# A change to a kernel

A Trainium2 kernel in raw Bass. Each change is traced through the code before it is run; then its result is given, and at the end why.

## The inputs

The reference program's inputs, by name, type and shape:

~~~text
x: float32 [8, 512, 256]
ctx_1024: float32 [8, 512, 256]
mask_BxS2_bf1: bool [8, 512]
L0_attn_W_q: float32 [256, 256]
L0_attn_W_k: float32 [256, 256]
L0_attn_W_v: float32 [256, 256]
L0_attn_W_g: float32 [256, 256]
L0_attn_W_o: float32 [256, 256]
L0_attn_log_decay: float32 [256]
L0_xattn_Wq: float32 [256, 1024]
L0_xattn_bq: float32 [1024]
L0_xattn_Wk: float32 [256, 1024]
L0_xattn_bk: float32 [1024]
L0_xattn_Wv: float32 [256, 1024]
L0_xattn_bv: float32 [1024]
L0_xattn_Wo: float32 [1024, 256]
L0_xattn_bo: float32 [256]
L0_ffn_fast_b: float32 [16, 16]
L0_ffn_w_fc: float32 [1024, 256]
L0_ffn_w_proj: float32 [256, 1024]
L0_ffn_u: float32 [1024, 16]
L0_ffn_v: float32 [16, 256]
L0_ffn_gate: float32 []
~~~

## The kernel

This version passes the check below. Parts that the changes do not touch are left out, as marked.

~~~python
from contextlib import ExitStack
import concourse.bass as bass
from concourse import mybir
ACT = mybir.ActivationFunctionType
ALU = mybir.AluOpType
AX = mybir.AxisListType
F32 = mybir.dt.float32
F32R = mybir.dt.float32r
BF16 = mybir.dt.bfloat16
U8 = mybir.dt.uint8
P = 128
B, T, D = 8, 512, 256
DK = D // P
NT = T // P
CHUNK = 32
HEADS, DH = 16, 64
HD = HEADS * DH
PAIRS = HEADS // 2
HALF = PAIRS // 2
HID = 1024
HK = HID // P
# ... lines 22 to 24 left out
LOWEST = -3e38
SCALE = DH ** -0.5
def split_matmul(pe, out, terms):
    n = len(terms)
    for i, (lh, ll, rh, rl) in enumerate(terms):
        pe.matmul(out, lh, rh, start=(i == 0), stop=False)
        pe.matmul(out, lh, rl, start=False, stop=False)
        mm = pe.matmul(out, ll, rh, start=False, stop=(i == n - 1))
    return mm
def full_matmul(pe, out, terms):
    for i, (l, r) in enumerate(terms):
        mm = pe.matmul(out, l, r, start=(i == 0), stop=(i == len(terms) - 1))
    return mm
def f32(ap):
    return ap.bitcast(F32)
# ... lines 40 to 46 left out
def decoder_layer(nc, a, out):
    x1_dram = nc.dram_tensor("x1_scratch", [D, B * T], F32, kind="Internal").ap()
    y2_dram = nc.dram_tensor("y2_scratch", [D, B * T], F32, kind="Internal").ap()
    with ExitStack() as whole:
        def sb(ctx, name, shape, dt):
            return ctx.enter_context(nc.sbuf_tensor(name, shape, dt))
        def sem(name):
            return whole.enter_context(nc.semaphore(name))
# ... lines 55 to 66 left out
        ps = whole.enter_context(nc.psum_tensor("ps", [P, 8, T], F32))
# ... lines 68 to 70 left out
        with ExitStack() as attention:
# ... lines 72 to 75 left out
            c["wo"] = sb(attention, "wo", [P, PAIRS, D], F32)
            with ExitStack() as ctx:
                la = linear_attention_phase(block, ctx, sb, sem, a, c, ps, x1_dram)
            with ExitStack() as ctx:
                ca = cross_attention_phase(block, ctx, sb, sem, a, c, ps, x1_dram, y2_dram, la, f)
        ffn_phase(block, f, ca, c, sem, y2_dram, out)
class Tail:
    pass
class FeedForward:
    RH = 4
    def __init__(self, ctx, sb, named_sem, c, ps):
        def sem(name):
            return named_sem("c_" + name)
        def sems(*names):
            return [sem(n) for n in names]
        self.c = c
# ... lines 92 to 100 stand in the diff
        self.sq2_sum, self.sq3_sum = (sb(ctx, n, [P, T], F32) for n in ("sq2_sum", "sq3_sum"))
        self.x_hi, self.x_lo = (sb(ctx, "cx_" + n, [P, 2, DK, T], F32R) for n in ("hi", "lo"))
        self.dev3, self.x3 = (sb(ctx, n, [P, DK, T], F32) for n in ("dev3", "x3"))
        self.est3, self.inv3, self.rs3 = (sb(ctx, n + "3", [P, T], F32) for n in ("est", "inv", "rs"))
        sb(ctx, "attention_tail", [P, 18 * T], F32)
# ... lines 106 to 111 stand in the diff
            "sq2_out", "sq2_sum_out", "var2_ps", "est2_out", "rs2_out", "x2_out", "x_split")
        self.h_ps, self.relu_out, self.hi_out, self.rr_out, self.lo_out, self.p_ps, self.y3_out = sems(
            "h_ps", "relu_out", "hi_out", "rr_out", "lo_out", "p_ps", "y3_out")
        self.HIDDEN = [ps[:, i, :] for i in (5, 6, 1, 2)]
# ... lines 116 to 122 stand in the diff
        for k in range(DK):
            act.activation(self.w_hi[:, k], self.c["wfc"][:, k], ACT.Copy).then_inc(self.w_round, 1)
    def weights_lo(self, dve, k):
        dve.wait_ge(self.w_round, k + 1)
        dve.tensor_tensor(self.w_lo[:, k], self.c["wfc"][:, k], f32(self.w_hi[:, k]), ALU.subtract).then_inc(
            self.w_split, 1)
    def ternary(self, pool):
        pool.tensor_copy(self.tern[:], self.c["tern"][:]).then_inc(self.tern_out, 1)
    def norm2_square(self, act, b, par):
        if par:
            act.wait_ge(self.y_in[1], 8 * (b - 1) + 16)
        else:
            act.wait_ge(self.y_in[0], 8 * b + 16)
        if not (isinstance(b, int) and b == 0):
            act.wait_ge(self.sq2_sum_out, b)
        act.activation(self.sq2[:], self.y2[:, par], ACT.Square).then_inc(self.sq2_out, 1)
    def norm_root(self, act, stat, norm, var_ps, est_out, rs_out, b, first):
        est, inv = norm
        act.wait_ge(var_ps, b + 1)
        if not first:
            act.wait_ge(rs_out, 2 * b)
        act.activation(inv[:], stat, ACT.Ln, bias=self.c["eps"][:, 0:1]).then_inc(est_out, 1)
        act.wait_ge(est_out, 3 * b + 1)
# ... lines 146 to 151 stand in the diff
        dve.wait_ge(self.sq2_out, b + 1)
        if not first:
            dve.wait_ge(self.var2_ps, b)
        dve.tensor_tensor(self.sq2_sum[:], self.sq2[:, 0], self.sq2[:, 1], ALU.add).then_inc(self.sq2_sum_out, 1)
    def var2_first(self, pe):
        pe.wait_ge(self.sq2_sum_out, 1)
        pe.matmul(self.STAT2_FIRST, self.c["mean_w"][:], self.sq2_sum[:], start=True, stop=True).then_inc(
            self.var2_ps, 1)
    def inverse_root(self, dve, stat, norm, est_out, rs_out, b):
        est, inv, rs = norm
        dve.wait_ge(est_out, 3 * b + 3)
        dve.scalar_tensor_tensor(out=rs[:], in0=stat, scalar=self.c["eps"][:, 0:1], in1=inv[:], op0=ALU.add,
                                 op1=ALU.mult).then_inc(rs_out, 1)
        dve.wait_ge(rs_out, 2 * b + 1)
# ... lines 166 to 184 stand in the diff
    la = Tail()
    wfc = sb(ctx, "wfc_raw", [P, DK, HID], F32)
# ... lines 187 to 198 left out
    w_hi["WoT"] = sb(ctx, "WoT_l0_hi", [P, DK, D], F32R)
    w_lo["WoT"] = sb(ctx, "WoT_l0_lo", [P, DK, D], F32R)
# ... lines 201 to 206 left out
    v = sb(ctx, "v_tok", [P, NT, D], F32)
# ... lines 208 to 235 left out
    v_ps, v_out, s_ps, s_out = sem("v_ps"), sem("v_out"), sem("s_ps"), sem("s_out")
    o_ps, gate_used, og_split = sem("o_ps"), sem("gate_used"), sem("og_split")
    y_ps, y_out = sem("y_ps"), sem("y_out")
    y_sum_out, sq_sum_out = sem("y_sum_out"), sem("sq_sum_out")
    mean_ps, dev_out, sq_out, var_ps = sem("mean_ps"), sem("dev_out"), sem("sq_out"), sem("var_ps")
    est_out, rs_out, x1_out, stored = sem("est_out"), sem("rs_out"), sem("x1_out"), sem("stored")
# ... lines 242 to 246 left out
    QO, G, VY, S, ST = ps[:, 0:2, :], ps[:, 2:4, :], ps[:, 4:6, :], ps[:, 6, :], ps[:, 7, :]
# ... lines 248 to 288 left out
        la.store_last = store_last
    @block.gpsimd
    def _(pool):
# ... lines 292 to 312 left out
        for k in range(DK):
            rows = slice(k * HK // DK, (k + 1) * HK // DK)
# ... lines 315 to 318 left out
    def _(act):
# ... lines 320 to 337 left out
        def values(b):
            for n in range(2):
                act.wait_ge(v_ps, 2 * b + n + 1)
                act.activation(v[:, 2 * n:2 * n + 2], VY[:, n].rearrange("p (t n) -> p t n", n=D),
                               ACT.Copy).then_inc(v_out, 1)
            if not (isinstance(b, int) and b == 0):
                act.preload_act_table_set("natural_log_exp_and_others")
# ... lines 345 to 369 left out
        la.square_last = lambda: square(B - 1)
        la.deviation_last = lambda: deviation(B - 1)
    @block.vector
    def _(dve):
# ... lines 374 to 424 left out
        def sum_squares(b):
            dve.wait_ge(sq_out, b + 1)
            dve.wait_ge(mean_ps, b + 1)
            dve.tensor_tensor(tile_sum[:], sq[:, 0], sq[:, 1], ALU.add).then_inc(sq_sum_out, 1)
        def subtract_mean(b):
            dve.wait_ge(mean_ps, b + 1)
            dve.wait_ge(y_out, 2 * b + 2)
            if not (isinstance(b, int) and b == 0):
                dve.wait_ge(x1_out, b)
            mean = ST.rearrange("p (o t) -> p o t", o=1).to_broadcast([P, DK, T])
            dve.tensor_tensor(dev[:], y[:], mean, ALU.subtract).then_inc(dev_out, 1)
# ... lines 436 to 442 left out
        def normalise(b):
            dve.wait_ge(est_out, 3 * b + 3)
            if not (isinstance(b, int) and b == 0):
                dve.wait_ge(x1_out, b)
            dve.scalar_tensor_tensor(out=rs[:], in0=ST, scalar=c["eps"][:, 0:1], in1=inv[:], op0=ALU.add,
                                     op1=ALU.mult).then_inc(rs_out, 1)
            dve.wait_ge(rs_out, 2 * b + 1)
            dve.scalar_tensor_tensor(out=rs[:], in0=rs[:], scalar=-3.0, in1=est[:], op0=ALU.add,
                                     op1=ALU.mult).then_inc(rs_out, 1)
            dve.wait_ge(rs_out, 2 * b + 2)
            if not (isinstance(b, int) and b == 0):
                dve.wait_ge(stored, 16 * b)
            dve.scalar_tensor_tensor(out=x1[:], in0=dev[:], scalar=-0.5,
                                     in1=rs[:].rearrange("p (o t) -> p o t", o=1).to_broadcast([P, DK, T]),
                                     op0=ALU.mult, op1=ALU.mult).then_inc(x1_out, 1)
# ... lines 458 to 486 left out
        def compare_out(k):
            rows = slice(k * HK // DK, (k + 1) * HK // DK)
# ... lines 489 to 492 left out
            dve.scalar_tensor_tensor(out=wpr[:, rows], in0=bounds, scalar=-0.5, in1=wpr[:, rows],
                                     op0=ALU.mult, op1=ALU.is_gt).then_inc(f_below, 1)
        def step(b, par, last):
# ... lines 496 to 506 left out
            if not last:
                normalise(b - 1)
# ... lines 509 to 515 left out
        dve.tensor_tensor(scale[:], wabs[:, 0], wabs[:, 1], ALU.add).then_inc(f_sum, 1)
        gated(0)
        dve.wait_ge(f_mid_ps, 1)
        dve.tensor_copy(mid[:], ST[0:RANK, 0:D]).then_inc(f_mid, 1)
        dve.wait_ge(f_abs, 2)
        dve.tensor_reduce(psc[:], wabs[:].rearrange("p k (j n) -> p n (k j)", n=D), AX.X, ALU.add).then_inc(f_sum, 1)
        for b in range(1, B):
# ... lines 523 to 532 stand in the diff
        pe.wait_ge(qk_in, 32)
        for m in range(DK):
            mm = full_matmul(pe, ps[:, 0, m * D:(m + 1) * D],
                             [(raw["Wq"][:, k, m * P:(m + 1) * P], raw["Wk"][:, k, :]) for k in range(DK)])
        mm.then_inc(m_ps, 1)
        def project(bank, w, r_hi, r_lo, m):
            return split_matmul(pe, bank, [(w_hi[w][:, k, m * P:(m + 1) * P], w_lo[w][:, k, m * P:(m + 1) * P],
                                            r_hi[:, k], r_lo[:, k]) for k in range(DK)])
        def queries(b, par):
            if not (isinstance(b, int) and b == 0):
                pe.wait_ge(gate_used, b)
            for m in range(DK):
                project(QO[:, m], "M", x_hi[:, par], x_lo[:, par], m).then_inc(qm_ps, 1)
        def outputs(b):
            pe.wait_ge(og_split, 2 * b + 2)
            pe.wait_ge(v_out, 2 * b + 2)
            for m in range(DK):
                project(VY[:, m], "WoT", og_hi, og_lo, m).then_inc(y_ps, 1)
        def gates(b, par):
            pe.wait_ge(x_split, 2 * b + 2)
            if not (isinstance(b, int) and b == 0):
                pe.wait_ge(g_out, b)
            for m in range(DK):
                mm = project(G[:, m], "WgT", x_hi[:, par], x_lo[:, par], m)
            mm.then_inc(g_ps, 1)
# ... lines 558 to 565 left out
        def values(b, par, tiles):
            if not (isinstance(b, int) and b == 0):
                pe.wait_ge(y_out, 2 * b)
            vb = VY.rearrange("p a (t n) -> p (a t) n", n=D)
            for t in tiles:
                mm = full_matmul(pe, vb[:, t], [(x[:, par, k, t * P:(t + 1) * P], wv[:, k, :]) for k in range(DK)])
                if t % 2:
                    mm.then_inc(v_ps, 1)
        def scores(b, par):
# ... lines 575 to 577 left out
            for t in range(NT):
                tok = slice(t * P, (t + 1) * P)
                mm = full_matmul(pe, S[:, tok], [(x[:, par, k, tok], qm[:, k, tok]) for k in range(DK)])
            mm.then_inc(s_ps, 1)
        def attend(b):
            pe.wait_ge(s_out, b + 1)
            pe.wait_ge(v_out, 2 * b + 2)
            for m in range(DK):
                for t in range(NT):
                    mm = pe.matmul(QO[:, m, t * P:(t + 1) * P], v[:, t, m * P:(m + 1) * P], s[:, t],
# ... lines 588 to 597 left out
        def step(b, par):
# ... lines 599 to 614 left out
        def scale_means():
# ... lines 616 to 621 left out
            for m in range(DK):
                mm = pe.matmul(S[:, D + 2 * m:D + 2 * m + 2], psc[:, m * P:(m + 1) * P], c["ones_w"][:, 0:2],
                               start=True, stop=True)
            mm.then_inc(f_ps, 1)
        def low_rank(k):
            pe.wait_ge(v_out, 2 * k + 6)
            for n in range(2):
                mm = pe.matmul(VY[:, n], mid[:, k * P:(k + 1) * P], uT[:, n * T:(n + 1) * T], start=True, stop=True)
# ... lines 630 to 639 left out
        la.outputs_last = lambda: outputs(B - 1)
        la.mean_last = lambda: mean(B - 1)
        la.variance_last = lambda: variance(B - 1)
    la.raw_in, la.vec_in, la.f_step, la.stored, la.stage_split = raw_in, vec_in, f_step, stored, stage_split
    la.qm_ps, la.g_out, la.s_out, la.gate_used, la.y_out, la.rs_out = qm_ps, g_out, s_out, gate_used, y_out, rs_out
    return la
def cross_attention_phase(block, ctx, sb, named_sem, a, c, ps, x1_dram, y2_dram, la, f):
    def sem(name):
        return named_sem("b_" + name)
    ca = Tail()
# ... lines 650 to 653 left out
    wo_hi, wo_lo = (sb(ctx, "wo_" + n, [P, PAIRS, D], F32R) for n in ("hi", "lo"))
# ... lines 655 to 659 left out
    junk = sb(ctx, "junk", [P, 2, 2, T], BF16)
# ... lines 661 to 663 left out
    q_hi, q_lo, k_hi, k_lo = (sb(ctx, n, [P, 2, T], F32R) for n in ("q_hi", "q_lo", "k_hi", "k_lo"))
    mask_u8 = sb(ctx, "mask_u8", [P, T], U8)
    mask = sb(ctx, "mask", [P, T], F32)
    mcol_u8 = sb(ctx, "mcol_u8", [P, NT], U8)
    mcol = sb(ctx, "mcol", [P, NT], F32)
    nmx = sb(ctx, "nmx", [P, NT, P], F32R)
    ones_r = sb(ctx, "ones_r", [P, P], F32R)
    wo = c["wo"]
    wo_sum, bo = sb(ctx, "wo_sum", [P, PAIRS], F32), sb(ctx, "bo_centred", [P, DK], F32)
    x_in, ctx_in, mask_in, mcol_in, res_in = (sem(n) for n in ("x_in", "ctx_in", "mask_in", "mcol_in", "res_in"))
    consts, mask_done, mcol_out = sem("consts"), sem("mask_done"), sem("mcol_out")
    x_rounded, x_split, c_rounded, c_split = sem("x_rounded"), sem("x_split"), sem("c_rounded"), sem("c_split")
    q_ps, q_hi_out, q_lo_out = sem("q_ps"), sem("q_hi_out"), sem("q_lo_out")
    k_ps, k_hi_out, k_lo_out = sem("k_ps"), sem("k_hi_out"), sem("k_lo_out")
    smax_ps, nm_out, row_ps, row_out = sem("smax_ps"), sem("nm_out"), sem("row_ps"), sem("row_out")
    st_ps, exp_out, pv_ps, pvc_out, acc_out = sem("st_ps"), sem("exp_out"), sem("pv_ps"), sem("pvc_out"), sem("acc_out")
    den_ps, log_out, recip0_out = sem("den_ps"), sem("log_out"), sem("recip0_out")
    wo_split = sem("wo_split")
    wo_centred, bo_ps, bo_centred = sem("wo_centred"), sem("bo_ps"), sem("bo_centred")
    newton, norm_out, att_hi_out, att_out = sem("newton"), sem("norm_out"), sem("att_hi_out"), sem("att_out")
    v_ps, v_out, o_ps, o_out, stored = sem("v_ps"), sem("v_out"), sem("o_ps"), sem("o_out"), sem("stored")
    OWN = (slice(0, DH), slice(DH, P))
# ... lines 686 to 691 stand in the diff
    def per_pair(b, p):
        return b * PAIRS + p
    @block.sync
    def _(sp):
        def load_masks(b):
            sp.dma_start(mask_u8[:], row_of(a["mask"], b).partition_broadcast(P)).then_inc(mask_in, 16)
            cols = a["mask_cols"][b] if isinstance(b, int) else \
                a["mask_cols"][bass.ds(b, 1)].rearrange("b p k -> (b p) k")
            sp.dma_start(mcol_u8[:], cols).then_inc(mcol_in, 16)
        def next_load(b):
# ... lines 702 to 705 left out
            sp.wait_ge(mask_done, b)
# ... lines 707 to 733 left out
    def _(pool):
        def add_key_tiles(g, par, kt, first):
            total = acc[:, par]
            pool.wait_ge(exp_out, 4 * g + kt + 1)
            if kt == 1:
                if not first:
                    pool.wait_ge(den_ps, g - 1)
                pool.tensor_tensor(total, prob[:, 0], prob[:, 1], ALU.add).then_inc(acc_out, 1)
            else:
                pool.wait_ge(acc_out, 3 * g + kt - 1)
                pool.tensor_tensor(total, total, prob[:, kt], ALU.add).then_inc(acc_out, 1)
        def split_x(b):
            pool.wait_ge(x_rounded, b + 1)
            pool.tensor_tensor(x_lo[:], raw_x, f32(x_hi[:]), ALU.subtract).then_inc(x_split, 1)
# ... lines 748 to 759 stand in the diff
                add_key_tiles(g, p % 2, 1, first and p < 2)
                if p == PAIRS - 2 and not last:
                    split_x(b + 1)
                add_key_tiles(g, p % 2, 2, False)
# ... lines 764 to 769 stand in the diff
        pool.memset(f32(nmx[:]), 0.0).then_inc(consts, 1)
        pool.memset(f32(ones_r[:]), 1.0).then_inc(consts, 1)
        pool.wait_ge(la.raw_in, 32)
        pool.tensor_copy(c_hi[:], raw_c).then_inc(c_rounded, 1)
# ... lines 774 to 780 stand in the diff
        batch(B - 1, False, True)
    @block.scalar
    def _(act):
# ... lines 784 to 793 left out
        def values_copied(g, par, first):
# ... lines 795 to 797 left out
            act.activation(pvc[:, par], PV, ACT.Copy).then_inc(pvc_out, 1)
# ... lines 799 to 815 left out
        def keys_hi(g, p, bank=KEY):
            act.wait_ge(k_ps, g + 1)
            act.activation(k_hi[:, p % 2], bank, ACT.Identity, bias=c["bk"][:, p:p + 1]).then_inc(k_hi_out, 1)
        def queries_hi(g, p, bank=QUERY):
            act.wait_ge(q_ps, g + 1)
            act.activation(q_hi[:, p % 2], bank, ACT.Identity, bias=c["bq"][:, p:p + 1]).then_inc(q_hi_out, 1)
        def values_out(b, tiles):
            for i in tiles:
                kt, n = divmod(i, 2)
                act.wait_ge(v_ps, 8 * b + i + 1)
                act.activation(v[:, kt, n * T:(n + 1) * T], VAL[i % 2], ACT.Copy).then_inc(v_out, 1)
        def round_x(b):
            act.wait_ge(x_in, 16 * b)
            act.wait_ge(q_ps, PAIRS * b)
            act.activation(x_hi[:], raw_x, ACT.Copy).then_inc(x_rounded, 1)
        def round_c(b):
            act.wait_ge(ctx_in, 16 * b)
            act.wait_ge(k_ps, PAIRS * b)
            act.activation(c_hi[:], raw_c, ACT.Copy).then_inc(c_rounded, 1)
        def batch(b, first, last):
            for p in range(PAIRS):
                g = per_pair(b, p)
                head = first and p == 0
                nxt = not (last and p == PAIRS - 1)
                nxt2 = not (last and p >= PAIRS - 2)
                p2 = (p + 2) % PAIRS
                for i in range(NT):
                    exps(b, g, i, head)
                if p == PAIRS - 2 and not last:
# ... lines 845 to 850 stand in the diff
                    reciprocal_estimate(g - 1, first and p == 1)
                values_copied(g, p % 2, first and p < 2)
# ... lines 853 to 855 left out
                    act.wait_ge(la.stored, 16 * B)
                if p > 0:
# ... lines 858 to 865 stand in the diff
                        round_c(b + 1)
                    queries_hi(g + 2, p2)
                if p == PAIRS - 1 and not last:
                    act.wait_ge(pv_ps, PAIRS * (b + 1))
                    values_out(b + 1, range(2 * NT))
        act.wait_ge(la.vec_in, 16 * 5)
        act.wait_ge(la.f_step, 3 * DK + DK)
        for g in range(2):
            keys_hi(g, g, FIRST_KEY[g])
        for g in range(2):
            queries_hi(g, g, FIRST_QUERY[g])
# ... lines 877 to 886 left out
        def last_reciprocal():
            reciprocal_estimate(PAIRS * B - 1, False)
        def last_attended():
            attended_hi(B - 1, PAIRS * B - 1, PAIRS - 1, False)
        ca.last_reciprocal_estimate, ca.last_attended_hi = last_reciprocal, last_attended
    @block.vector
    def _(dve):
        tiles_scored = dve.alloc_register("tiles_scored")
        def prepare_mask(b, first):
            dve.wait_ge(mask_in, 16 * b + 16)
            if not first:
                dve.wait_ge(nm_out, 8 * PAIRS * b)
            dve.tensor_scalar(mask[:], mask_u8[:], 1.0, -MASKED, ALU.subtract, ALU.mult).then_inc(mask_done, 1)
        def prepare_mask_columns(b, first):
# ... lines 901 to 903 left out
            dve.tensor_scalar(mcol[:], mcol_u8[:], 1.0, -MASKED, ALU.subtract, ALU.mult).then_inc(mcol_out, 1)
        def negated_maxima(b, g, p):
            if p == 0:
                dve.wait_ge(mask_done, b + 1)
            for t in range(NT):
                if isinstance(b, int):
                    dve.wait_ge(smax_ps, NT * g + t + 1)
                else:
                    dve.wait_ge(smax_ps, tiles_scored)
                    dve.reg_add(tiles_scored, tiles_scored, 1)
# ... lines 914 to 919 stand in the diff
            dve.wait_ge(newton, 2 * g + 1)
            dve.scalar_tensor_tensor(out=DEN, in0=DEN, scalar=2.0, in1=recip0[:], op0=ALU.subtract,
                                     op1=ALU.mult).then_inc(newton, 1)
        def normalise(g, p):
            dve.wait_ge(newton, 2 * g + 2)
            dve.wait_ge(pvc_out, g + 1)
            dve.scalar_tensor_tensor(out=DEN, in0=pvc[:, p % 2], scalar=-1.0, in1=DEN, op0=ALU.mult,
                                     op1=ALU.mult).then_inc(norm_out, 1)
        def attended_lo(g, p):
            dve.wait_ge(att_hi_out, g + 1)
            dve.scalar_tensor_tensor(out=att_lo[:, p % HALF], in0=DEN, scalar=c["bv"][:, p:p + 1],
                                     in1=f32(att_hi[:, p % HALF]), op0=ALU.add, op1=ALU.subtract).then_inc(att_out, 1)
        def keys_lo(g, p, bank=KEY):
            dve.wait_ge(k_hi_out, g + 1)
            dve.scalar_tensor_tensor(out=k_lo[:, p % 2], in0=bank, scalar=c["bk"][:, p:p + 1],
                                     in1=f32(k_hi[:, p % 2]), op0=ALU.add, op1=ALU.subtract).then_inc(k_lo_out, 1)
        def queries_lo(g, p, bank=QUERY):
            dve.wait_ge(q_hi_out, g + 1)
            dve.scalar_tensor_tensor(out=q_lo[:, p % 2], in0=bank, scalar=c["bq"][:, p:p + 1],
                                     in1=f32(q_hi[:, p % 2]), op0=ALU.add, op1=ALU.subtract).then_inc(q_lo_out, 1)
        def projected_out(b, half, first):
            if half == 0:
# ... lines 942 to 946 left out
            for m in range(DK):
                dve.wait_ge(o_ps, DK * (2 * b + half) + m + 1)
                if half == 0:
                    dve.scalar_tensor_tensor(out=y2[:, m], in0=OUT[m], scalar=bo[:, m:m + 1],
                                             in1=x_res[:, m], op0=ALU.add, op1=ALU.add).then_inc(o_out, 1)
                else:
                    dve.tensor_tensor(y2[:, m], OUT[m], y2[:, m], ALU.add).then_inc(o_out, 1)
        def batch(b, first, last):
            for p in range(PAIRS):
                g = per_pair(b, p)
                nxt = not (last and p == PAIRS - 1)
                nxt2 = not (last and p >= PAIRS - 2)
                p2 = (p + 2) % PAIRS
                pn, bn = (p + 1, b) if p < PAIRS - 1 else (0, b + 1)
                if nxt:
                    negated_maxima(bn, g + 1, pn)
                if p == PAIRS - 2 and not last:
# ... lines 964 to 971 stand in the diff
                    attended_lo(g - 1, (p - 1) % PAIRS)
# ... lines 973 to 987 stand in the diff
        la.finish_y_last()
        la.normalise(B - 2)
        for g in range(2):
# ... lines 991 to 1007 stand in the diff
            batch(b, False, False)
        batch(B - 1, False, True)
        def last_reciprocal():
            reciprocal(PAIRS * B - 1)
            normalise(PAIRS * B - 1, PAIRS - 1)
        ca.last_reciprocal = last_reciprocal
        ca.last_attended_lo = lambda: attended_lo(PAIRS * B - 1, PAIRS - 1)
        ca.last_projected = lambda: projected_out(B - 1, 1, False)
    @block.tensor
    def _(pe):
        def heads(bank, w, r_hi, r_lo, p):
            cols = slice(p * P, (p + 1) * P)
# ... lines 1020 to 1029 left out
        def key_scores(g, p, kt):
            par, cols, banks = p % 2, slice(kt * P, (kt + 1) * P), SCORE[kt % 2]
            if kt == 0:
                pe.wait_ge(k_lo_out, g + 1)
                pe.wait_ge(q_lo_out, g + 1)
                pe.wait_ge(row_out, g + 1)
            for n, (l, r) in enumerate(((k_hi, q_hi), (k_lo, q_hi), (k_hi, q_lo))):
                for h in range(2):
                    pe.matmul(banks[:, h], l[OWN[h], par, cols], r[OWN[h], par], start=(n == 0), stop=False)
            for h in range(2):
                mm = pe.matmul(banks[:, h], ones_r[OWN[h], :], shift[OWN[h], :], start=False, stop=True)
            mm.then_inc(st_ps, 1)
        def max_scores(g, p, t):
            par, toks = p % 2, slice(t * P, (t + 1) * P)
# ... lines 1044 to 1049 stand in the diff
                mm = pe.matmul(ROW[:, t * P:(t + 1) * P], nmx[:, t, :], c["ident"][:], start=True, stop=True)
            mm.then_inc(row_ps, 1)
        def weighted_values(g, p, tiles):
            for kt in tiles:
                if kt == 0:
                    pe.wait_ge(exp_out, 4 * g + 3)
                for h in range(2):
                    cols = slice((2 * p + h) * DH, (2 * p + h + 1) * DH)
                    mm = pe.matmul(PV[OWN[h], :], v[:, kt, cols], prob[:, kt, h, :],
                                   start=(kt == 0), stop=(kt == NT - 1))
            if tiles[-1] == NT - 1:
                mm.then_inc(pv_ps, 1)
        def sums(g, par):
            pe.wait_ge(acc_out, 3 * g + 3)
            for h in range(2):
                mm = pe.matmul(DEN[OWN[h], :], c["ones_w"][:, 0:DH], acc[:, par, h, :], start=True, stop=True)
            mm.then_inc(den_ps, 1)
        def values(b, tiles):
            for i in tiles:
                kt, n = divmod(i, 2)
                if i >= 2:
                    pe.wait_ge(v_out, 8 * b + i - 1)
                split_matmul(pe, VAL[i % 2], [
                    (c_hi[:, k, kt * P:(kt + 1) * P], c_lo[:, k, kt * P:(kt + 1) * P],
                     c["wv_hi"][:, k, n * T:(n + 1) * T], c["wv_lo"][:, k, n * T:(n + 1) * T])
# ... lines 1075 to 1081 stand in the diff
                for i in range(HALF):
                    p = HALF * half + i
                    if m == 0 and i == HALF - 1:
                        pe.wait_ge(att_out, PAIRS * b + p + 1)
                    pe.matmul(OUT[m], wo_hi[:, p, cols], att_hi[:, i], start=(i == 0), stop=False)
                    pe.matmul(OUT[m], wo_lo[:, p, cols], att_hi[:, i], start=False, stop=False)
                    mm = pe.matmul(OUT[m], wo_hi[:, p, cols], att_lo[:, i], start=False, stop=(i == HALF - 1))
                mm.then_inc(o_ps, 1)
        def batch(b, first, last):
            for p in range(PAIRS):
                g = per_pair(b, p)
                head = first and p == 0
                nxt = not (last and p == PAIRS - 1)
                nxt2 = not (last and p >= PAIRS - 2)
# ... lines 1096 to 1099 left out
                if nxt:
                    pe.wait_ge(q_hi_out, g + 2)
                    if p == 0:
                        pe.wait_ge(v_out, 8 * b + 8)
                    if p == 1 and not first:
                        pe.wait_ge(o_out, 2 * DK * b - 1)
                    if p == HALF + 1:
                        pe.wait_ge(o_out, 2 * DK * b + 1)
                    max_scores(g + 1, pn, 0)
# ... lines 1109 to 1116 stand in the diff
                    if p == 1 and not first:
                        pe.wait_ge(o_out, 2 * DK * b)
                    if p == HALF + 1:
                        pe.wait_ge(o_out, 2 * DK * b + DK)
                    max_scores(g + 1, pn, 1)
                pe.wait_ge(exp_out, 4 * g + 1)
                key_scores(g, p, 2)
                if nxt:
                    pe.wait_ge(nm_out, 8 * g + 10)
                    max_scores(g + 1, pn, 2)
                pe.wait_ge(exp_out, 4 * g + 2)
                key_scores(g, p, 3)
                if nxt:
                    pe.wait_ge(nm_out, 8 * g + 12)
# ... lines 1131 to 1149 stand in the diff
                    values(b + 1, range(2 * NT))
        pe.wait_ge(la.stage_split, 2 * 2 * DK * 3)
        pe.wait_ge(la.g_out, B)
        for g in range(2):
            keys(0, g, g, FIRST_KEY[g])
        la.outputs_last()
        pe.wait_ge(la.s_out, B)
        for g in range(2):
            queries(0, g, g, FIRST_QUERY[g])
        pe.wait_ge(la.vec_in, 16 * 5)
# ... lines 1160 to 1183 stand in the diff
        batch(B - 1, False, True)
        def last_sums():
            pe.wait_ge(att_out, PAIRS * B - 1)
            sums(PAIRS * B - 1, 1)
        ca.last_sums = last_sums
        ca.last_project = lambda: project(B - 1, 1, False)
    ca.acc_out, ca.pvc_out, ca.o_out, ca.stored, ca.exp_out = acc_out, pvc_out, o_out, stored, exp_out
    return ca
def ffn_phase(block, f, ca, c, named_sem, y2_dram, out):
    def sem(name):
        return named_sem("c_" + name)
# ... lines 1195 to 1197 left out
    pscale, RH, HIDDEN, OUT, STAT2, STAT3 = c["pscale"], f.RH, f.HIDDEN, f.OUT, f.STAT2, f.STAT3
    r, rr, h_hi, h_lo = f.r, f.rr, f.h_hi, f.h_lo
    y3, dev3, sq3, x3, y3_sum, sq3_sum = f.y3, f.dev3, f.sq3, f.x3, f.y3_sum, f.sq3_sum
    @block.sync
    def _(sp):
        def load(b):
            sp.wait_ge(f.x2_out, b - 1)
            sp.wait_ge(ca.stored, 16 * b + 16)
# ... lines 1206 to 1217 left out
    def _(pool):
        def batch(b, first):
            for i in range(HK):
# ... lines 1221 to 1224 left out
                pool.tensor_tensor(rr[:, n, :], r[:, n, :], r[:, n, :], ALU.mult).then_inc(f.rr_out, 1)
# ... lines 1226 to 1229 left out
    def _(act):
        def norm3_root(b, first):
            f.norm_root(act, STAT3, (f.est3, f.inv3), var3_ps, est3_out, rs3_out, b, first)
        def hidden(b, i, first):
            n = HK * b + i
            act.wait_ge(f.h_ps, n + 1)
            if not (first and i < RH):
                act.wait_ge(f.rr_out, n - RH + 1)
            act.activation(r[:, i % RH, :], HIDDEN[i % RH], ACT.Relu).then_inc(f.relu_out, 1)
            act.wait_ge(f.relu_out, n + 1)
            if i == 0 and not first:
                act.wait_ge(f.p_ps, 2 * b)
            act.activation(h_hi[:, i, :], r[:, i % RH, :], ACT.Square).then_inc(f.hi_out, 1)
# ... lines 1243 to 1259 stand in the diff
            if not first:
                norm3_root(b - 1, second)
# ... lines 1262 to 1271 left out
    def _(dve):
        def sum_y3(b, first):
# ... lines 1274 to 1276 left out
            dve.tensor_tensor(y3_sum[:], y3[:, 0], y3[:, 1], ALU.add).then_inc(y3_sum_out, 1)
        def sum_squares3(b, first):
            dve.wait_ge(dev3_out, b + 1)
            dve.tensor_tensor(sq3[:], dev3[:], dev3[:], ALU.mult).then_inc(sq3_out, 1)
# ... lines 1281 to 1283 left out
            dve.tensor_tensor(sq3_sum[:], sq3[:, 0], sq3[:, 1], ALU.add).then_inc(sq3_sum_out, 1)
        def hidden_lo(b, i):
# ... lines 1286 to 1288 left out
            dve.tensor_tensor(h_lo[:, i, :], rr[:, i % RH, :], f32(h_hi[:, i, :]), ALU.subtract).then_inc(f.lo_out, 1)
        def residual(b, par, first):
            for m in range(DK):
# ... lines 1292 to 1294 left out
                dve.scalar_tensor_tensor(out=y3[:, m], in0=OUT[m], scalar=pscale[:, m:m + 1],
                                         in1=f.x2[:, par, m], op0=ALU.mult, op1=ALU.add).then_inc(f.y3_out, 1)
        def deviate3(b, first):
# ... lines 1298 to 1300 left out
            dve.tensor_tensor(dev3[:], y3[:], STAT3.rearrange("p (o t) -> p o t", o=1).to_broadcast([P, DK, T]),
                              ALU.subtract).then_inc(dev3_out, 1)
        def normalise3(b, first):
# ... lines 1304 to 1306 left out
            dve.scalar_tensor_tensor(out=x3[:], in0=dev3[:], scalar=-0.5, in1=f.both(f.rs3), op0=ALU.mult,
                                     op1=ALU.mult).then_inc(x3_out, 1)
        def batch(b, par, first, second, last):
            if not first:
# ... lines 1311 to 1328 stand in the diff
            if first:
                ca.last_projected()
            for i in (6, 7):
                hidden_lo(b, i)
            if not last:
                f.normalise2(dve, b + 1, 1 - par)
# ... lines 1335 to 1349 left out
    def _(pe):
        def var2(b):
            pe.wait_ge(f.sq2_sum_out, b + 1)
            pe.wait_ge(f.rs2_out, 2 * b)
            pe.matmul(STAT2, c["mean_w"][:], f.sq2_sum[:], start=True, stop=True).then_inc(f.var2_ps, 1)
        def mean3(b, first):
# ... lines 1356 to 1358 left out
            pe.matmul(STAT3, c["mean_w"][:], y3_sum[:], start=True, stop=True).then_inc(mean3_ps, 1)
# ... lines 1360 to 1362 left out
        def hidden(b, par, i, first):
            if i == 0:
                pe.wait_ge(f.x_split, 2 * b + 2)
            if not (first and i < RH):
                pe.wait_ge(f.relu_out, HK * b + i - RH + 1)
            cols = slice(i * P, (i + 1) * P)
            split_matmul(pe, HIDDEN[i % RH], [(f.w_hi[:, k, cols], f.w_lo[:, k, cols], f.x_hi[:, par, k],
                                               f.x_lo[:, par, k]) for k in range(DK)]).then_inc(f.h_ps, 1)
        def project(b, m, tiles):
            for k in tiles:
                pe.wait_ge(f.lo_out, HK * b + k + 1)
                w = f.tern[:, k, m * P:(m + 1) * P]
                pe.matmul(OUT[m], w, h_hi[:, k, :], start=(k == 0), stop=False)
                mm = pe.matmul(OUT[m], w, h_lo[:, k, :], start=False, stop=(k == HK - 1))
# ... lines 1377 to 1387 stand in the diff
                hidden(b, par, i, first)
            if first:
                ca.last_project()
                pe.wait_ge(ca.pvc_out, PAIRS * B)
            if not last:
                var2(b + 1)
            for i in (6, 7):
                hidden(b, par, i, first)
            if first:
                pe.wait_ge(ca.o_out, 2 * DK * B)
            else:
                pe.wait_ge(f.y3_out, 2 * b)
            project(b, 0, range(0, 6))
            if not first:
                var3(b - 1)
            project(b, 0, (6, 7))
            project(b, 1, range(HK))
# ... lines 1405 to 1450 left out
~~~

## The check

Each version is built for the chip and then run in the instruction-level simulator with its race detector on. The run must end, and the outputs must be finite and agree with the reference within bounds. A version can fail by a data race, a semaphore race, a deadlock, NaN or inf, wrong values, a read of memory that it has not written, or a refusal by the build. The simulator fills memory that was never written with NaN and refuses most reads of bytes that still belong to an earlier tile.

## Change 1, to the kernel above

~~~diff
--- before.py
+++ after.py
@@ -92,9 +92,9 @@
         self.w_hi = sb(ctx, "wfc_hi", [P, DK, HID], F32R)
         self.w_lo = sb(ctx, "wfc_lo", [P, DK, HID], F32R)
         self.tern = sb(ctx, "tern_r", [P, HK, D], F32R)
+        self.y3, self.sq3 = (sb(ctx, n, [P, DK, T], F32) for n in ("y3", "sq3"))
+        self.x2 = sb(ctx, "x2", [P, 2, DK, T], F32)
         self.est2, self.inv2, self.rs2 = (sb(ctx, n + "2", [P, T], F32) for n in ("est", "inv", "rs"))
-        self.x2 = sb(ctx, "x2", [P, 2, DK, T], F32)
-        self.y3, self.sq3 = (sb(ctx, n, [P, DK, T], F32) for n in ("y3", "sq3"))
         self.y3_sum = sb(ctx, "y3_sum", [P, T], F32)
         self.y2 = sb(ctx, "y2_c", [P, 2, DK, T], F32)
         self.sq2 = sb(ctx, "sq2", [P, DK, T], F32)
@@ -106,6 +106,8 @@
         self.r = sb(ctx, "relu", [P, self.RH, T], F32)
         self.rr = sb(ctx, "relu2", [P, self.RH, T], F32)
         self.h_hi, self.h_lo = (sb(ctx, "h_" + n, [P, HK, T], F32R) for n in ("hi", "lo"))
+        self.var2 = self.y3_sum
+        self.var2_out = sem("var2_out")
         self.y_in = sems("y_in_even", "y_in_odd")
         self.stored, self.w_round, self.w_split, self.tern_out = sems("stored", "w_round", "w_split", "tern_out")
         self.sq2_out, self.sq2_sum_out, self.var2_ps, self.est2_out, self.rs2_out, self.x2_out, self.x_split = sems(
@@ -116,7 +118,7 @@
         self.STAT2_FIRST, self.STAT2, self.STAT3 = ps[:, 2, :], ps[:, 0, :], ps[:, 3, :]
         self.OUT = (ps[:, 4, :], ps[:, 7, :])
     def stat2(self, b):
-        return self.STAT2_FIRST if isinstance(b, int) and b == 0 else self.STAT2
+        return self.var2[:] if isinstance(b, int) and b == 0 else self.STAT2
     def both(self, tile):
         return tile[:].rearrange("p (o t) -> p o t", o=1).to_broadcast([P, DK, T])
     def weights_hi(self, act):
@@ -146,6 +148,11 @@
         act.activation(est[:], inv[:], ACT.Exp, scale=-0.5).then_inc(est_out, 1)
         act.wait_ge(est_out, 3 * b + 2)
         act.activation(inv[:], est[:], ACT.Square).then_inc(est_out, 1)
+    def norm2_first(self, act):
+        act.wait_ge(self.var2_ps, 1)
+        act.activation(self.var2[:], self.STAT2_FIRST, ACT.Copy).then_inc(self.var2_out, 1)
+        act.wait_ge(self.var2_out, 1)
+        self.norm2_root(act, 0, True)
     def norm2_root(self, act, b, first):
         self.norm_root(act, self.stat2(b), (self.est2, self.inv2), self.var2_ps, self.est2_out, self.rs2_out, b, first)
     def sum_squares2(self, dve, b, first):
@@ -166,19 +173,29 @@
         dve.scalar_tensor_tensor(out=rs[:], in0=rs[:], scalar=-3.0, in1=est[:], op0=ALU.add,
                                  op1=ALU.mult).then_inc(rs_out, 1)
         dve.wait_ge(rs_out, 2 * b + 2)
-    def normalise2(self, dve, b, par):
+    def root2(self, dve, b):
+        if isinstance(b, int) and b == 0:
+            dve.wait_ge(self.var2_out, 1)
         self.inverse_root(dve, self.stat2(b), (self.est2, self.inv2, self.rs2), self.est2_out, self.rs2_out, b)
+    def scale2(self, dve, b, par):
         if not (isinstance(b, int) and b < 2):
             dve.wait_ge(self.y3_out, 2 * b - 2)
         dve.scalar_tensor_tensor(out=self.x2[:, par], in0=self.y2[:, par], scalar=-0.5, in1=self.both(self.rs2),
                                  op0=ALU.mult, op1=ALU.mult).then_inc(self.x2_out, 1)
+    def split2_hi(self, dve, b, par):
         dve.wait_ge(self.x2_out, b + 1)
         if not (isinstance(b, int) and b < 2):
             dve.wait_ge(self.h_ps, HK * b - HK)
         dve.tensor_copy(self.x_hi[:, par], self.x2[:, par]).then_inc(self.x_split, 1)
+    def split2_lo(self, dve, b, par):
         dve.wait_ge(self.x_split, 2 * b + 1)
         dve.tensor_tensor(self.x_lo[:, par], self.x2[:, par], f32(self.x_hi[:, par]), ALU.subtract).then_inc(
             self.x_split, 1)
+    def normalise2(self, dve, b, par):
+        self.root2(dve, b)
+        self.scale2(dve, b, par)
+        self.split2_hi(dve, b, par)
+        self.split2_lo(dve, b, par)
 def linear_attention_phase(block, ctx, sb, named_sem, a, c, ps, x1_dram):
     def sem(name):
         return named_sem("a_" + name)
@@ -523,10 +540,8 @@
             step(b, b % 2, b == B - 1)
         la.normalise = normalise
         la.finish_y_last = lambda: finish_y(B - 1, 1)
-        def deviate_last():
-            subtract_mean(B - 1)
-            sum_squares(B - 1)
-        la.deviate_last = deviate_last
+        la.subtract_mean_last = lambda: subtract_mean(B - 1)
+        la.sum_squares_last = lambda: sum_squares(B - 1)
     @block.tensor
     def _(pe):
         pe.wait_ge(setup, 2)
@@ -686,6 +701,7 @@
     SCORE = (ps[:, 0:2, :], ps[:, 2:4, :])
     SMAX = (ps[:, 4:6, :], ps[:, 6:8, :])
     FIRST_KEY, FIRST_QUERY = (ps[:, 2, :], ps[:, 3, :]), (ps[:, 6, :], ps[:, 0, :])
+    FIRST_SMAX = (FIRST_KEY, FIRST_QUERY)
     PV, ROW, KEY, QUERY, DEN = ps[:, 0, :], ps[:, 1, :], ps[:, 2, :], ps[:, 6, :], ps[:, 3, :]
     VAL = (ps[:, 4, :], ps[:, 5, :])
     OUT = (ps[:, 4, :], ps[:, 7, :])
@@ -748,12 +764,12 @@
         def split_c(b):
             pool.wait_ge(c_rounded, b + 1)
             pool.tensor_tensor(c_lo[:], raw_c, f32(c_hi[:]), ALU.subtract).then_inc(c_split, 1)
-        def split_output_weight():
+        def split_output_weight(n):
+            rows = slice(n * HALF, n * HALF + HALF)
             pool.wait_ge(wo_centred, 2)
-            pool.wait_ge(la.y_out, 2 * B)
-            pool.tensor_copy(wo_hi[:], wo[:]).then_inc(wo_split, 1)
-            pool.wait_ge(wo_split, 1)
-            pool.tensor_tensor(wo_lo[:], wo[:], f32(wo_hi[:]), ALU.subtract).then_inc(wo_split, 1)
+            pool.tensor_copy(wo_hi[:, rows], wo[:, rows]).then_inc(wo_split, 1)
+            pool.wait_ge(wo_split, 2 * n + 1)
+            pool.tensor_tensor(wo_lo[:, rows], wo[:, rows], f32(wo_hi[:, rows]), ALU.subtract).then_inc(wo_split, 1)
         def batch(b, first, last):
             for p in range(PAIRS):
                 g = per_pair(b, p)
@@ -764,6 +780,10 @@
                 add_key_tiles(g, p % 2, 3, False)
                 if p == PAIRS - 3 and not last:
                     split_c(b + 1)
+                if first and p == 2:
+                    split_output_weight(0)
+                if first and p == HALF:
+                    split_output_weight(1)
                 if last and p == PAIRS - 2:
                     pool.wait_ge(q_ps, PAIRS * B)
                     f.ternary(pool)
@@ -774,7 +794,6 @@
         split_c(0)
         pool.tensor_copy(x_hi[:], raw_x).then_inc(x_rounded, 1)
         split_x(0)
-        split_output_weight()
         batch(0, True, False)
         with pool.Fori(1, B - 1) as b:
             batch(b, False, False)
@@ -845,6 +864,8 @@
                     round_x(b + 1)
                 if last and p == HALF - 2:
                     f.norm2_square(act, 0, 0)
+                if last and p == HALF - 1:
+                    f.norm2_first(act)
                 if last and p == PAIRS - 2:
                     f.weights_hi(act)
                 if not head:
@@ -858,8 +879,6 @@
                     attended_hi(b, g - 1, p - 1, first)
                 elif not first:
                     attended_hi(b - 1, g - 1, PAIRS - 1, False)
-                if last and p == PAIRS - 2:
-                    f.norm2_root(act, 0, True)
                 if nxt2:
                     keys_hi(g + 2, p2)
                     if p == PAIRS - 3 and not last:
@@ -914,6 +933,19 @@
                 for h in range(2):
                     dve.tensor_tensor_reduce(junk[:, t % 2, h], SMAX[t % 2][:, h], mask[:], -1.0, -LOWEST, ALU.add,
                                              ALU.min, nmx[:, t, h * DH:h * DH + 1]).then_inc(nm_out, 1)
+        def first_maxima(t):
+            dve.wait_ge(smax_ps, t + 1)
+            for h in range(2):
+                dve.tensor_tensor_reduce(junk[:, t % 2, h], FIRST_SMAX[t % 2][h], mask[:], -1.0, -LOWEST, ALU.add,
+                                         ALU.min, nmx[:, t, h * DH:h * DH + 1]).then_inc(nm_out, 1)
+        def centre_output_weight(step):
+            if step == 0:
+                dve.tensor_reduce(wo_sum[:], wo[:], AX.X, ALU.add).then_inc(wo_centred, 1)
+            else:
+                dve.wait_ge(wo_centred, 1)
+                means = wo_sum[:].rearrange("p (k o) -> p k o", o=1).to_broadcast([P, PAIRS, D])
+                dve.scalar_tensor_tensor(out=wo[:], in0=means, scalar=-1.0 / D, in1=wo[:], op0=ALU.mult,
+                                         op1=ALU.add).then_inc(wo_centred, 1)
         def reciprocal(g):
             dve.wait_ge(recip0_out, g + 1)
             dve.tensor_tensor(DEN, DEN, recip0[:], ALU.mult).then_inc(newton, 1)
@@ -964,8 +996,6 @@
                     prepare_mask(b + 1, False)
                 if p == PAIRS - 1 and not last:
                     prepare_mask_columns(b + 1, False)
-                if last and p == PAIRS - 2:
-                    f.weights_lo(dve, 0)
                 if not (first and p == 0):
                     reciprocal(g - 1)
                     normalise(g - 1, (p - 1) % PAIRS)
@@ -973,15 +1003,24 @@
                 if nxt2:
                     keys_lo(g + 2, p2)
                     queries_lo(g + 2, p2)
+                if first and p < 2:
+                    centre_output_weight(p)
                 if p == 0 and not first:
                     projected_out(b - 1, 1, False)
                 if p == HALF:
                     projected_out(b, 0, first)
                 if last and p == HALF - 2:
                     f.sum_squares2(dve, 0, True)
+                if last and p == HALF - 1:
+                    f.root2(dve, 0)
+                if last and p == HALF + 1:
+                    f.scale2(dve, 0, 0)
                 if last and p == PAIRS - 2:
+                    f.split2_hi(dve, 0, 0)
+                    f.split2_lo(dve, 0, 0)
+                    f.weights_lo(dve, 0)
+                if last and p == PAIRS - 1:
                     f.weights_lo(dve, 1)
-                    f.normalise2(dve, 0, 0)
         dve.wait_ge(la.vec_in, 16 * 5)
         for g in range(2):
             keys_lo(g, g, FIRST_KEY[g])
@@ -991,17 +1030,18 @@
             queries_lo(g, g, FIRST_QUERY[g])
         prepare_mask(0, True)
         prepare_mask_columns(0, True)
-        la.deviate_last()
-        dve.tensor_reduce(wo_sum[:], wo[:], AX.X, ALU.add).then_inc(wo_centred, 1)
-        la.normalise(B - 1)
-        dve.wait_ge(wo_centred, 1)
-        dve.scalar_tensor_tensor(out=wo[:], in0=wo_sum[:].rearrange("p (k o) -> p k o", o=1).to_broadcast([P, PAIRS, D]),
-                                 scalar=-1.0 / D, in1=wo[:], op0=ALU.mult, op1=ALU.add).then_inc(wo_centred, 1)
+        dve.wait_ge(mask_done, 1)
+        dve.wait_ge(consts, 2)
+        first_maxima(0)
+        first_maxima(1)
+        la.subtract_mean_last()
+        first_maxima(2)
+        la.sum_squares_last()
+        first_maxima(3)
         dve.wait_ge(bo_ps, 1)
         dve.tensor_tensor(bo[:], c["bo"][:], ps[:, 1, 0:1].to_broadcast([P, DK]), ALU.subtract).then_inc(bo_centred, 1)
         dve.wait_ge(bo_centred, 1)
-        dve.wait_ge(consts, 2)
-        negated_maxima(0, 0, 0)
+        la.normalise(B - 1)
         batch(0, True, False)
         dve.reg_mov(tiles_scored, NT * (per_pair(1, 0) + 1) + 1)
         with dve.Fori(1, B - 1) as b:
@@ -1044,6 +1084,11 @@
             for h in range(2):
                 mm = pe.matmul(SMAX[t % 2][:, h], q_hi[OWN[h], par, toks], k_hi[OWN[h], par], start=True, stop=True)
             mm.then_inc(smax_ps, 1)
+        def first_max_scores(t):
+            toks = slice(t * P, (t + 1) * P)
+            for h in range(2):
+                mm = pe.matmul(FIRST_SMAX[t % 2][h], q_hi[OWN[h], 0, toks], k_hi[OWN[h], 0], start=True, stop=True)
+            mm.then_inc(smax_ps, 1)
         def maxima_to_row(g):
             pe.wait_ge(nm_out, 8 * g + 8)
             for t in range(NT):
@@ -1075,7 +1120,7 @@
                     for k in range(DK)]).then_inc(v_ps, 1)
         def project(b, half, first):
             if first:
-                pe.wait_ge(wo_split, 2)
+                pe.wait_ge(wo_split, 2 * half + 2)
             pe.wait_ge(att_out, PAIRS * b + HALF * half + HALF - 1)
             for m in range(DK):
                 cols = slice(m * P, (m + 1) * P)
@@ -1109,8 +1154,6 @@
                     pe.wait_ge(k_lo_out, g + 2)
                 if not (first and p < 2):
                     pe.wait_ge(att_out, g - 1)
-                if last and p == PAIRS - 1:
-                    pe.wait_ge(f.rs2_out, 1)
                 key_scores(g, p, 1)
                 if nxt:
                     pe.wait_ge(q_lo_out, g + 2)
@@ -1131,19 +1174,21 @@
                     max_scores(g + 1, pn, 3)
                 weighted_values(g, p, (0, 1))
                 pe.wait_ge(exp_out, 4 * g + 4)
+                if last and p == HALF - 1:
+                    f.var2_first(pe)
                 if not head:
                     sums(g - 1, (p + 1) % 2)
                 weighted_values(g, p, (2, 3))
-                if last and p == PAIRS - 2:
-                    f.var2_first(pe)
                 if nxt:
                     maxima_to_row(g + 1)
                 if nxt2:
                     b2 = b if p < PAIRS - 2 else b + 1
+                    if last and p == HALF - 1:
+                        pe.wait_ge(f.var2_out, 1)
                     keys(b2, g + 2, p2)
                     queries(b2, g + 2, p2)
                 if p == 0 and not first:
-                    project(b - 1, 1, False)
+                    project(b - 1, 1, True)
                 if p == HALF:
                     project(b, 0, first)
                 if p == PAIRS - 1 and not last:
@@ -1160,24 +1205,25 @@
         for m in range(DK):
             mm = pe.matmul(ps[:, 1, 0:1], c["mean_w"][:], c["bo"][:, m:m + 1], start=(m == 0), stop=(m == DK - 1))
         mm.then_inc(bo_ps, 1)
+        pe.wait_ge(k_lo_out, 2)
+        first_max_scores(0)
+        pe.wait_ge(q_lo_out, 2)
+        first_max_scores(1)
         pe.wait_ge(la.y_out, 2 * B)
         values(0, (0, 1))
         la.mean_last()
-        values(0, (2, 3, 4))
+        values(0, (2, 3))
+        pe.wait_ge(nm_out, 2)
+        first_max_scores(2)
+        values(0, (4,))
+        pe.wait_ge(nm_out, 4)
+        first_max_scores(3)
         la.variance_last()
-        values(0, (5, 6, 7))
-        pe.wait_ge(v_out, 8)
-        pe.wait_ge(q_lo_out, 2)
-        pe.wait_ge(k_lo_out, 2)
-        for t in range(NT):
-            if t == 1:
-                pe.wait_ge(la.rs_out, 2 * B - 1)
-            if t > 1:
-                pe.wait_ge(nm_out, 2 * t - 2)
-            max_scores(0, 0, t)
-        pe.wait_ge(consts, 2)
+        values(0, (5, 6))
         pe.wait_ge(bo_centred, 1)
         maxima_to_row(0)
+        values(0, (7,))
+        pe.wait_ge(la.rs_out, 2 * B - 1)
         batch(0, True, False)
         with pe.Fori(1, B - 1) as b:
             batch(b, False, False)
@@ -1243,17 +1289,16 @@
         def batch(b, par, first, second, last):
             if first:
                 act.wait_ge(ca.acc_out, 3 * PAIRS * B)
-            for i in (0, 1, 2):
-                hidden(b, i, first)
+            hidden(b, 0, first)
             if first:
                 ca.last_reciprocal_estimate()
-            if not last:
-                f.norm2_square(act, b + 1, 1 - par)
-            for i in (3, 4):
+            for i in (1, 2):
                 hidden(b, i, first)
             if first:
                 ca.last_attended_hi()
-            for i in (5, 6, 7):
+            if not last:
+                f.norm2_square(act, b + 1, 1 - par)
+            for i in (3, 4, 5, 6, 7):
                 hidden(b, i, first)
             if not last:
                 f.norm2_root(act, b + 1, False)
@@ -1311,18 +1356,18 @@
                 residual(b - 1, 1 - par, second)
                 sum_y3(b - 1, second)
             hidden_lo(b, 0)
+            if first:
+                ca.last_reciprocal()
             hidden_lo(b, 1)
             hidden_lo(b, 2)
             if first:
-                ca.last_reciprocal()
+                ca.last_attended_lo()
             if not last:
                 f.sum_squares2(dve, b + 1, False)
             hidden_lo(b, 3)
             if not first:
                 deviate3(b - 1, second)
             hidden_lo(b, 4)
-            if first:
-                ca.last_attended_lo()
             hidden_lo(b, 5)
             if not first:
                 sum_squares3(b - 1, second)
@@ -1377,11 +1422,11 @@
             if tiles[-1] == HK - 1:
                 mm.then_inc(f.p_ps, 1)
         def batch(b, par, first, second, last):
-            for i in (0, 1, 2):
-                hidden(b, par, i, first)
+            hidden(b, par, 0, first)
             if first:
                 ca.last_sums()
-            hidden(b, par, 3, first)
+            for i in (1, 2, 3):
+                hidden(b, par, i, first)
             if not first:
                 mean3(b - 1, second)
             for i in (4, 5):
~~~

### Trace

**Step 1. The hunks in order.**
- FeedForward allocation: y3, sq3 and x2 now come before est2/inv2/rs2. `var2` is a second name for `y3_sum`, and `var2_out` is new.
- `stat2(0)` returns `var2` in SBUF instead of bank 2.
- `norm2_first` (ScalarE) copies bank 2 to `var2`. `normalise2` is cut into `root2`, `scale2`, `split2_hi` and `split2_lo`.
- `deviate_last` is split into `subtract_mean_last` and `sum_squares_last`.
- `FIRST_SMAX` is banks (2,3) for even t and (6,0) for odd t.
- Pool: `split_output_weight(n)` works in halves inside batch 0 at p=2 and p=4. The `la.y_out` wait goes.
- ScalarE: `norm2_first` at last p=3; `norm2_root` at p=6 goes.
- DVE: `first_maxima`, `centre_output_weight` (batch 0, p=0 and 1), and the norm2 parts spread over last p=3 to 7. The startup order changes.
- PE: `first_max_scores`; `project` waits `2 * half + 2`; the `rs2_out` wait goes; `var2_first` moves to p=3 with a `var2_out` wait; the startup is reordered.
- FFN: the last pair's sums, reciprocal and attended parts come earlier.

**Step 2. FeedForward layout.** In bytes from the end of tern, the old order was est2/inv2/rs2 at 0 to 6K, x2 at 6 to 14K, y3 at 14 to 18K and sq3 at 18 to 22K. The new order is y3 0 to 4K, sq3 4 to 8K, x2 8 to 16K, est2/inv2/rs2 16 to 22K. `y3_sum` stays at 22K and the total is unchanged. Which attention buffers share these bytes stands in lines left out. For x2, `scale2` at p=5 follows `queries_lo(7)`, whose `q_hi_out` wait puts it after the last queries. For est2 at p=3 the printed lines do not decide.

**Step 3. Can bank 2 be written by `var2_first` while it is in use?** At last p=3, with g the pair index, `key_scores(g, p, 3)` fills banks 2 and 3. PE then waits `exp_out, 4 * g + 4`, so ScalarE has read them. `var2_first` waits `sq2_sum_out, 1`, produced by DVE at the end of p=2. ScalarE reaches `norm2_first` right after its four exps and waits `var2_ps, 1`; those exps need nothing from after `var2_first`. PE writes bank 2 again only in `keys`, after `pe.wait_ge(self.var2_out, 1)` under the name f. Bank and cycle are both clean.

**Step 4. `var2` as operand.** ScalarE writes it, waits `var2_out, 1`, then Ln reads it. DVE `root2` waits `var2_out, 1`, then est_out 3. The later DVE write through `y3_sum` follows DVE's own read, and the Ln read lies behind est_out. The removed `rs2_out` wait guarded bank 2, which no reader of statistics now touches after var2_out. FFN `var2(1)` still waits `rs2_out, 2`.

**Step 5. Output weight.** DVE reduces wo at p=0 (wo_centred 1) and centres it at p=1 (2). Pool at p=2 waits 2: half 0 gives wo_split 1 and 2, half 1 waits for 3 and ends at 4. `project(0, 0)` at p=4 waits 2. `project(b - 1, 1, True)` waits 4, which Pool reaches in p=4 of batch 0. The dropped `la.y_out` wait: Pool at p=2 has waited for exp_out, which follows st_ps, which follows PE's `la.y_out, 2 * B`. That order survives by transitivity.

**Step 6. The startup on PE, line by line.** PE issues keys for g=0,1 into banks 2 and 3, `la.outputs_last()`, the `la.s_out` wait, queries for g=0,1 into banks 6 and 0, and the `la.vec_in` wait. Then come the two bo matmuls into bank 1 with bo_ps, and:
`pe.wait_ge(k_lo_out, 2)`
`first_max_scores(0)`.
The matmuls at t=0 write banks 2 and 3 and read `q_hi[OWN[h], 0, 0:128]` and `k_hi[OWN[h], 0]`.

Banks 2 and 3: k_lo_out 2 comes after both keys_lo reads, which came after both keys_hi reads. That half is covered, and k_hi is too.

Who writes `q_hi[:, 0]`? ScalarE does, in `queries_hi(0, 0, FIRST_QUERY[0])`, after `act.wait_ge(q_ps, 1)`, with `.then_inc(q_hi_out, 1)`. Does any wait that PE has passed imply q_hi_out ≥ 1?
- k_lo_out 2 is raised by DVE `keys_lo(1, 1)`. DVE has then seen only k_hi_out 2. Its queries_lo calls come later, after `la.finish_y_last()` and `la.normalise(B - 2)`.
- ScalarE raises k_hi_out 2 before it begins `queries_hi`.
- la.s_out and la.vec_in come from the earlier phase and its loads, and q_ps is incremented by PE's own queries, so none follows this write.

The helpers `keys` and `queries` are left out. A wait inside them would run before the call's own q_ps increment; `queries(0, 0, 0)` cannot wait for a result of itself. Only a wait inside the g=1 call could help, and nothing printed calls for one: bank 0 and slot 1 are distinct from g=0's.

**Step 7. Does the removed block explain it?** The old startup had `pe.wait_ge(q_lo_out, 2)` and `pe.wait_ge(k_lo_out, 2)` before all of `max_scores(0, 0, t)`. q_lo_out 2 implies q_hi_out 2. The new code puts the q_lo_out wait between t=0 and t=1, since only t=1 overwrites banks 6 and 0. It guards the banks, yet q_hi as an operand of t=0 loses its guard. Engines synchronise only through semaphores, as the Trainium skill's architecture overview says, so the ScalarE write and the TensorE read of q_hi are unordered.

**Step 8. How it would show in time.** After the last query matmul, PE has only two narrow bo matmuls to issue, and k_lo_out 2 may already stand. ScalarE must read bank 6 over 512 columns. The read can begin during or before that write; depending on timing the bytes are right or stale. The missing order exists on every schedule.

**Step 9. The rest of the startup.** t=1 waits q_lo_out 2, so banks 6 and 0 are read out. t=2 waits nm_out 2 and t=3 waits nm_out 4. DVE `first_maxima(0)` and `(1)` need smax_ps 1 and 2, and PE's q_lo_out wait is met by earlier DVE work. `subtract_mean_last` needs mean_last, issued after `values(0, (0, 1))`. bo_ps precedes all of this, and bo_centred precedes `maxima_to_row(0)` into bank 1. No cycle shows. nmx is safe by `consts, 2`; junk now precedes the la tail, and its alias is unprinted.

**Step 10. FFN tail.** `last_sums` (bank 3) after hidden 0 (bank 5) needs att_out PAIRS*B-1, raised in the attention batch. Estimate, reciprocal and attended follow in matching order on ScalarE and DVE. No loop appears.

**Step 11. Weighing.** The finding is the TensorE read of `q_hi[:, 0]` in `first_max_scores(0)` with no wait that reaches ScalarE's `queries_hi(0, 0)`. It is met early, in batch 0's startup, and on any schedule. Hidden aliases rank lower, being only possible. The forecast is a data race report; the doubt is a wait in the left-out helper.

Verdict before the run: it fails with a data race (chance of passing: 12 in 100).

### Result

The version failed with a data race.

~~~text
RaceCondition: Single-core race (core 0)
WRITE(q_hi) without proper synchronization with prior op READ(q_hi) which is PE instruction #535, but this WRITE is only synchronized with PE instructions through #526.
Prior Instruction I-3634 :  PE Matmult wait:S[b_k_lo_out]>=2 out=[dt.float32@ps_set+1024:[[4096, 128], [1, 512]]] in=[dt.float32r@k_hi_set:[[1024, 64], [1, 512]], dt.float32r@q_hi_set:[[1024, 64], [1, 128]]] start_tensor_calc=True stop_tensor_calc=True tile_size=(64, 128) tile_position=(0, 0) 
Current Instruction I-1746 : ACT Activation wait:S[b_q_ps]>=1 out=[dt.float32r@q_hi_set:[[1024, 128], [1, 512]]] in=[dt.float32@ps_set+3072:[[4096, 128], [1, 512]], dt.float32@bq_set:[[8, 128], [1, 1]], 1, 0] func=ActivationFunctionType.Identity  update:S[b_q_hi_out]++1
~~~

## Trying a fix

Step 6 found this. PE #535 is `first_max_scores(0)`, into bank 2 (`ps_set+1024`), reading `q_hi` slot 0 behind only `b_k_lo_out>=2`. I-1746 is ScalarE's `queries_hi(0, 0)` from bank 6, ordered with PE only through #526. PE needs `q_hi_out` 1 before t=0.

~~~diff
--- before.py
+++ after.py
@@ -1207,4 +1207,5 @@
         mm.then_inc(bo_ps, 1)
         pe.wait_ge(k_lo_out, 2)
+        pe.wait_ge(q_hi_out, 1)
         first_max_scores(0)
         pe.wait_ge(q_lo_out, 2)
~~~

The first `q_hi_out` increment belongs to the write of slot 0, so the read now follows it; the second comes from ScalarE after the first and is safe uncounted. ScalarE needs only PE's queries, issued earlier, so no cycle forms. t=1 to 3 stand behind `q_lo_out` 2. Space is unchanged. The remaining risk is a second fault hidden behind this one, above all the unprinted aliases of `junk`, `var2`, `est2` and `x2`. Chance of passing: 82 in 100.

The patched version passed the check.

The run confirms that `pe.wait_ge(q_hi_out, 1)` orders the t=0 read; the patched version was not run on a chip. It cures the fault and gives up only t=0 starting before slot 0 is rounded.

"needs only PE's queries" is false: ScalarE first waits on `la.vec_in`, `la.f_step` and `k_ps`, all implied by `k_lo_out` 2. Other waits also precede t=0, so "behind only" is false; none covers `q_hi`.

## Why change 1 failed

The rule is that engines order only through semaphores, from the Trainium skill's architecture overview. Before the change, `pe.wait_ge(q_lo_out, 2)` stood ahead of every startup maximum and implied both `q_hi` writes. t=0 reads only slot 0, so a count of 1 suffices. A chip has the same missing order and could use stale `q_hi` in the maxima (not run).

The trace in hindsight. The forecast of a data race was right. Step 6 decided it by asking which passed wait implies `q_hi_out` 1, and step 7 named the moved wait.

Step 3 is false in "PE writes bank 2 again only in `keys`": `key_scores` with kt 1 and 3 writes it too, though only after the `var2_out` wait. Step 7 is false in "only t=1 overwrites banks 6 and 0": t=3 does as well, through `FIRST_SMAX[t % 2]`. Step 1 is false in "the norm2 parts spread over last p=3 to 7": they end at p=6 with `split2_hi` and `split2_lo`, and p=7 holds only `f.weights_lo(dve, 1)`. None of these changes a conclusion.

Step 5's link from exp_out to st_ps rests on the left-out `exps`, and step 6 on partly unprinted helpers. The result settles that those helpers give no such order. The patched version keeps the layout of step 2 and the `junk` placement of step 9, so those doubts close for the check.

To carry over. When a wait is moved below an instruction it used to cover, check each operand of that instruction as well as its output banks: for an operand that another engine writes, some wait still passed must imply that write.
